# A change to a kernel

A Trainium2 kernel in raw Bass. Each change is traced through the code before it is run; then its result is given, and at the end why.

## The inputs

The reference program's inputs, by name, type and shape:

~~~text
L0_attn_hidden_states: float32 [4, 256, 512]
L0_attn_Wq: float32 [4096, 512]
L0_attn_bq: float32 [4096]
L0_attn_Wk: float32 [1024, 512]
L0_attn_bk: float32 [1024]
L0_attn_Wv: float32 [1024, 512]
L0_attn_bv: float32 [1024]
L0_attn_Wo: float32 [512, 4096]
L0_attn_M: float32 [8, 128, 128]
L0_attn_z: float32 [8, 128]
L0_ffn_W_base: float32 [512, 512]
L0_ffn_b_base: float32 [512]
L0_ffn_W_router: float32 [8, 512]
L0_ffn_A: float32 [8, 16, 512]
L0_ffn_B: float32 [8, 512, 16]
L1_attn_in_proj_w: float32 [18560, 512]
L1_attn_conv_w: float32 [10240, 1, 4]
L1_attn_conv_b: float32 [10240]
L1_attn_dt_bias: float32 [128]
L1_attn_A_log: float32 [128]
L1_attn_D: float32 [128]
L1_attn_norm_w: float32 [8192]
L1_attn_out_proj_w: float32 [512, 8192]
L1_ffn_W_up: float32 [512, 512]
L1_ffn_gate_w: float32 [4, 512]
L1_ffn_expert_bias: float32 [4]
L1_ffn_lora_A: float32 [4, 8, 512]
L1_ffn_lora_B: float32 [4, 512, 8]
~~~

## The kernel

This version passes the check below. Parts that the changes do not touch are left out, as marked.

~~~python
import concourse.bass as bass
import numpy as np
from concourse import mybir
from contextlib import ExitStack
F32 = mybir.dt.float32
F32R = mybir.dt.float32r
ALU = mybir.AluOpType
ACT = mybir.ActivationFunctionType
AX = mybir.AxisListType
P = 128
TOKENS, DIM = 1024, 512
NT = TOKENS // P
KT = DIM // P
HALF = 512
SEQS, CHUNKS = 4, 2
LN_EPS = 1e-5
AH, AG = 8, 4
DEN_EPS = 1e-6
SH, SP_, SG = 128, 64, 8
GH = SH // SG
UH = GH // 2
CT = UH * SP_ // P
INTER = SH * SP_
CONV_TILES = 2 + 2 * CT
PROJ_TILES = 2 + 4 * CT
TAPS = 4
PAR = CONV_TILES * (TAPS + 1) + 2 * 2 * CT
SSM_EPS = 1e-5
AW = 256
UNITS = SG * 2
UNIT = 2 * NT * UH + SEQS * UH
STEPS = 2 * NT
ORDER = [14, 10, 11, 15, 12, 13, 16, 17, 6, 0, 1, 7, 2, 3, 4, 5, 8, 9]
LEAD = 8
W_BUFS, WO_BUFS, ROW_BUFS = 3, CT, 4
def f(ap):
    return ap.bitcast(F32)
# ... lines 38 to 47 stand in the diff
        def sb(name, shape, dt=F32):
            return ctx.enter_context(nc.sbuf_tensor(name, shape, dt))
        x_saved = nc.dram_tensor("x_saved", (P, NT, DIM), F32, kind="Internal").ap()
        ncs_dram = nc.dram_tensor("ncs_rows", (NT, SH, P), F32, kind="Internal").ap()
        ecs_dram = nc.dram_tensor("ecs_rows", (SH, SEQS * P), F32, kind="Internal").ap()
        units_dram = nc.dram_tensor("units", (UNITS, P, UNIT), F32, kind="Internal").ap()
        bank = ctx.enter_context(nc.psum_tensor("bank", [P, 8, HALF], F32))
        ident = sb("ident", [P, P])
        xh = sb("xh", [P, KT, TOKENS], F32R)
        xl = sb("xl", [P, KT, TOKENS], F32R)
        w_bufs = sb("w_raw", [P, W_BUFS, KT, P]), sb("w_h", [P, 2, KT, P], F32R), sb("w_l", [P, 2, KT, P], F32R)
        x = sb("x", [P, NT, DIM])
        xdt = sb("xdt", [P, 2, UH * SP_])
        ssm_norm = Norm(nc, ctx, sems, "pn", x, ident, bank, xn=xdt)
# ... lines 62 to 81 stand in the diff
        def sb(name, shape, dt=F32):
            return ctx.enter_context(nc.sbuf_tensor(f"{tag}_{name}", shape, dt))
        def sem(name):
            return taken(nc, sems, (f"{tag}_{name}"))
        self.xn = sb("xn", [P, 2, DIM]) if xn is None else xn
        self.stats = sb("stats", [P, NT, 6])
        self.mv = sb("mv", [P, NT, 2])
        self.small = sb("small", [P, 6, NT])
        self.var_ready = sem("var_ready")
        self.sd_ready = sem("sd_ready")
        self.xn_ready = sem("xn_ready")
# ... lines 93 to 95 left out
        self.chain = sem("norm_chain")
    def statistics(self, nc, t):
        return nc.vector.bn_stats(self.stats[:, t, :], self.x[:, t, :])
def rsqrt_vector(nc, dve, link, small, sd_ready, waits=1):
    dve.wait_ge(sd_ready, waits)
    link(nc.vector.reciprocal(small[:, 2, :], small[:, 1, :]))
    link(nc.vector.tensor_tensor(small[:, 3, :], small[:, 2, :], small[:, 2, :], ALU.mult))
    link(nc.vector.tensor_tensor(small[:, 4, :], small[:, 3, :], small[:, 0, :], ALU.mult))
    link(nc.vector.tensor_scalar(small[:, 3, :], small[:, 4, :], -0.5, 1.5, ALU.mult, ALU.add))
    link(nc.vector.tensor_tensor(small[:, 5, :], small[:, 2, :], small[:, 3, :], ALU.mult))
def norm_vector(nc, dve, n, xh, xl, loaded=None):
    count = [0]
    def link(ins):
        count[0] += 1
        ins.then_inc(n.chain, 1)
        dve.wait_ge(n.chain, count[0])
# ... lines 112 to 117 left out
        last = nc.vector.bn_aggr(n.mv[:, t, :], n.stats[:, t, :])
# ... lines 119 to 121 left out
    link(nc.vector.scalar_tensor_tensor(out=n.small[:, 4, :], in0=n.mv[:, :, 0], scalar=-1.0,
                                        in1=n.small[:, 5, :], op0=ALU.mult, op1=ALU.mult))
    def normalise(t):
        if t >= 2:
            dve.wait_ge(n.turned, t - 1)
        nc.vector.tensor_scalar(n.xn[:, t % 2, :], n.x[:, t, :], n.small[:, 5, t:t + 1], n.small[:, 4, t:t + 1],
                                ALU.mult, ALU.add).then_inc(n.xn_ready, 1)
# ... lines 129 to 134 left out
        cols = slice(t * P, (t + 1) * P)
        nc.vector.tensor_tensor(xl[:, :, cols], n.bank[:, t % 2, :].rearrange("p (k c) -> p k c", k=KT),
                                f(xh[:, :, cols]), ALU.subtract).then_inc(n.lo_ready, 1)
def norm_scalar(nc, act, n, xh, between=None, after=None):
# ... lines 139 to 148 left out
def norm_tensor(nc, pe, n, after=None):
# ... lines 150 to 159 left out
def three_pass(nc, out, ah, al, bh, bl, first, last):
    nc.tensor.matmul(out, ah, bh, start=first, stop=False)
    nc.tensor.matmul(out, ah, bl, start=False, stop=False)
    return nc.tensor.matmul(out, al, bh, start=False, stop=last)
def attention_block(nc, sems, x, xh, xl, ident, bank, x_in, wq, bq, wo, mt, z, next_weights, next_norm):
    with ExitStack() as ctx:
        def sb(name, shape, dt=F32):
            return ctx.enter_context(nc.sbuf_tensor("a_" + name, shape, dt))
        def sem(name):
            return taken(nc, sems, ("a_" + name))
# ... lines 170 to 173 left out
        bq_sb = sb("bq", [P, AH])
        bq_neg = sb("bq_neg", [P, AH])
        z_sb = sb("z", [P, AH])
        mt_sb = sb("mt", [P, AH, P])
        wo_raw = sb("wo_raw", [P, 2, AG, DIM])
# ... lines 179 to 187 left out
        x_loaded = [sem(f"x_loaded{t}") for t in range(NT)]
# ... lines 189 to 206 left out
        out_done = sem("out_done")
        added = sem("added")
        chain = sem("chain")
# ... lines 210 to 297 left out
                def link(ins):
                    count[0] += 1
                    ins.then_inc(chain, 1)
                    dve.wait_ge(chain, count[0])
# ... lines 302 to 310 left out
                def add_out(h, t):
                    dve.wait_ge(out_done, h * NT + t + 1)
                    nc.vector.scalar_tensor_tensor(
                        out=x[:, t, :], in0=bank[:, 6 + t % 2, :], scalar=rden[:, h % 2, t:t + 1],
                        in1=x[:, t, :], op0=ALU.mult, op1=ALU.add).then_inc(added, 1)
# ... lines 316 to 380 left out
class ExpertWeights:
    def __init__(self, nc, ctx, sems, tag, w_base, w_a, w_router, w_b, bias, experts, rank):
        self.nc, self.sources = nc, (w_base, w_a, w_router, w_b, bias)
        self.experts, self.ER = experts, experts * rank
        def sb(name, shape, dt=F32):
            return ctx.enter_context(nc.sbuf_tensor(f"{tag}_{name}", shape, dt))
        self.base = [sb("wb_raw", [P, KT, DIM]), sb("wb_h", [P, KT, DIM], F32R), sb("wb_l", [P, KT, DIM], F32R)]
        self.a = [sb("wa_raw", [P, KT, AW]), sb("wa_h", [P, KT, AW], F32R), sb("wa_l", [P, KT, AW], F32R)]
        self.b = [sb("b_raw", [self.ER, DIM]), sb("b_h", [self.ER, DIM], F32R), sb("b_l", [self.ER, DIM], F32R)]
# ... lines 390 to 394 left out
    def pad(self, pool):
        self.nc.gpsimd.memset(self.a[0][:], 0.0).then_inc(self.pad_zeroed, 1)
    def load(self, sp):
        w_base, w_a, w_router, w_b, bias = self.sources
        ER, raw = self.ER, self.a[0]
        sp.wait_ge(self.pad_zeroed, 1)
        sp.dma_start(raw[:, :, 0:ER], w_a).then_inc(self.loaded, 16)
        sp.dma_start(raw[:, :, ER:ER + self.experts], w_router).then_inc(self.loaded, 16)
        sp.dma_start(self.b[0][:], w_b).then_inc(self.loaded, 16)
        sp.dma_start(self.bias[:], bias.to_broadcast([P, bias.shape[-1]])).then_inc(self.loaded, 16)
        sp.dma_start(self.base[0][:], w_base).then_inc(self.loaded, 16)
    def high(self, act):
        act.wait_ge(self.loaded, 80)
        for raw, hi, _ in (self.a, self.b, self.base):
            self.nc.scalar.activation(hi[:], raw[:], ACT.Copy).then_inc(self.w_hi, 1)
    def low(self, pool):
        for i, (raw, hi, lo) in enumerate((self.a, self.b, self.base)):
            pool.wait_ge(self.w_hi, i + 1)
            self.nc.gpsimd.tensor_tensor(lo[:], raw[:], f(hi[:]), ALU.subtract).then_inc(self.w_lo, 1)
def experts_block(nc, sems, tag, x, xh, xl, ident, bank, w, n, *, experts, rank, top2, scaling, split_low=False,
                  next_norm=None, out=None):
    ER = experts * rank
    wa_h, wa_l, wb_h, wb_l, b_h, b_l, bias_sb = *w.a[1:], *w.base[1:], *w.b[1:], w.bias
    with ExitStack() as ctx:
        def sb(name, shape, dt=F32):
            return ctx.enter_context(nc.sbuf_tensor(f"{tag}_{name}", shape, dt))
        def sem(name):
            return taken(nc, sems, (f"{tag}_{name}"))
        hl = sb("hl", [P, NT, ER + experts])
        rank_of = sb("rank_of", [P, experts])
        sel = sb("sel", [P, 6, NT, experts])
        m = sb("m", [P, 8, NT])
        hw = sb("hw", [P, NT, ER])
        hwt_h = sb("hwt_h", [ER, 2, HALF], F32R)
        hwt_l = sb("hwt_l", [ER, 2, HALF], F32R)
        rank_ready = sem("rank_ready")
        biased = sem("biased")
        a_done = sem("a_done")
        a_read = sem("a_read")
        logits_ready = sem("logits_ready")
        probs_ready = sem("probs_ready")
        hw_ready = sem("hw_ready")
        hw_turned = sem("hw_turned")
        hwt_hi = sem("hwt_hi")
        hwt_ready = sem("hwt_ready")
        out_done = sem("out_done")
        added = sem("added")
        stored = sem("stored")
        chain = sem("chain")
        with nc.Block() as block:
            @block.sync
            def _(sp):
                if out is not None:
                    for t in range(NT):
                        sp.wait_ge(added, t + 1)
                        sp.dma_start(out[t], x[:, t, :]).then_inc(stored, 16)
                    sp.wait_ge(stored, 16 * NT)
            @block.gpsimd
            def _(pool):
                if split_low:
                    w.low(pool)
                for e in range(experts):
                    last = nc.gpsimd.memset(rank_of[:, e:e + 1], float(experts - e))
                last.then_inc(rank_ready, 1)
                if top2:
                    pool.wait_ge(n.xn_ready, NT)
                    nc.gpsimd.tensor_tensor(x[:], x[:], bias_sb[:].unsqueeze(1).to_broadcast([P, NT, DIM]),
                                            ALU.add).then_inc(biased, 1)
            @block.scalar
            def _(act):
                def read_a(t):
                    if t >= 0:
                        act.wait_ge(a_done, t + 1)
                        nc.scalar.activation(hl[:, t, :], bank[:, 2 + t % 2, 0:ER + experts],
                                             ACT.Copy).then_inc(a_read, 1)
# ... lines 470 to 481 left out
                def link(ins):
                    count[0] += 1
                    ins.then_inc(chain, 1)
                    dve.wait_ge(chain, count[0])
# ... lines 486 to 542 left out
            def _(pe):
                def base(t):
                    pe.wait_ge(w.w_lo, 3)
                    if t >= 4:
                        pe.wait_ge(added, t - 3)
                    tok = slice(t * P, (t + 1) * P)
                    for k in range(KT):
                        three_pass(nc, bank[:, 4 + t % 4, :], xh[:, k, tok], xl[:, k, tok],
                                   wb_h[:, k, :], wb_l[:, k, :], k == 0, False)
# ... lines 552 to 573 left out
                for t in range(NT):
                    hf, cols = t // (NT // 2), slice(t % (NT // 2) * P, (t % (NT // 2) + 1) * P)
                    pe.wait_ge(hwt_ready, hf + 1)
                    three_pass(nc, bank[:, 4 + t % 4, :], hwt_h[:, hf, cols], hwt_l[:, hf, cols],
                               b_h[:], b_l[:], False, True).then_inc(out_done, 1)
                    if 4 <= t + 3 < NT:
                        base(t + 3)
def project_half(nc, bank, w_h, w_l, xh, xl, j, hf):
    cols = slice(hf * HALF, (hf + 1) * HALF)
    for k in range(KT):
# ... lines 584 to 591 stand in the diff
        return taken(nc, sems, ("m_" + name))
    CW = UH * P
    XW = UH * SP_
    CONV_PAR = CONV_TILES * (TAPS + 1)
    par_all = sb("par_all", [P, SG, PAR])
    par_conv = sb("par_conv", [P, CONV_PAR])
# ... lines 598 to 605 stand in the diff
    unit = sb("unit", [P, 2, UNIT])
    z_h = sb("z_h", [P, 2, CT, P], F32R)
# ... lines 608 to 611 left out
    sq_acc = sb("sq_acc", [P, NT, P])
    ones = sb("ones", [P, 1])
    zg = sb("zg", [P, CT, P])
    z_l = sb("z_l", [P, 2, CT, P], F32R)
    wo_raw = sb("wo_raw", [P, WO_BUFS, DIM])
    wo_h = sb("wo_h", [P, CT, DIM], F32R)
    wo_l = sb("wo_l", [P, CT, DIM], F32R)
# ... lines 619 to 627 stand in the diff
    packed = acc[:].rearrange("p t d -> p (t d)")[:, 0:UNITS * UNIT].rearrange("p (u c) -> p u c", u=UNITS)
    bias = sb("bias", [P, 1])
# ... lines 630 to 635 stand in the diff
    dt_split = sem("dt_split")
    dt_mm = sem("dt_mm")
# ... lines 638 to 642 left out
    chain = sem("chain")
# ... lines 644 to 649 left out
    x_stored = sem("x_stored")
# ... lines 651 to 661 left out
    w_split = sem("w_split")
# ... lines 663 to 669 left out
    proj_done = sem("proj_done")
# ... lines 671 to 673 left out
    gate_done = sem("gate_done")
# ... lines 675 to 693 left out
    sq_summed = sem("sq_summed")
    z_ready = sem("z_ready")
    zh_ready = sem("zh_ready")
    zl_ready = sem("zl_ready")
# ... lines 698 to 704 stand in the diff
    gate_index = {n: n - sum(is_conv[:n]) for n in range(TILES) if not is_conv[n]}
    CONVS, GATES = len(conv_index), len(gate_index)
    LEAD_CONVS, LEAD_GATES = sum(is_conv[:LEAD]), LEAD - sum(is_conv[:LEAD])
# ... lines 708 to 712 left out
    def at(g, s):
        return g * STEPS + (s + 1 + STEPS)
    def pair(g, s):
        return g * (STEPS // 2) + (s // 2 + 1 + STEPS // 2)
    def tile_at(g, m):
        return g * TILES + (m + 1 + TILES)
    def conv_at(g, m):
        return g * CONVS + ((m // TILES) * CONVS + conv_index[m % TILES] + 1 + CONVS)
    def gate_at(g, m):
        return g * GATES + ((m // TILES) * GATES + gate_index[m % TILES] + 1 + GATES)
# ... lines 723 to 732 left out
    def place(m):
# ... lines 734 to 737 left out
        return xc[:, half, j, :] if j < CT else gate[:, half, j - CT, :]
    def conv_par(m):
        j = ORDER[m % TILES]
        return (j if j < 2 + CT else j - CT) * (TAPS + 1)
    def both(m):
# ... lines 743 to 748 stand in the diff
            step(-1, s, "lead")
        for g in range(SG):
            kind = "first" if g == 0 else "last" if g == SG - 1 else "middle"
            for s in range(STEPS):
                step(g, s, kind)
    with nc.Block() as block:
        @block.sync
        def _(sp):
# ... lines 757 to 778 left out
            def load_e(g, s):
                g, s = g + s // STEPS, s % STEPS
                b, slot = s % NT // CHUNKS, s // 2 % 2
                for part in range(2):
                    sp.dma_start(e[part * SP_:(part + 1) * SP_, slot, :, :],
                                 ecs_units[g, s // NT, part, :, b].unsqueeze(0).to_broadcast([SP_, CT, P])
                                 ).then_inc(e_loaded[slot], 16)
            def load_unit(g, half):
# ... lines 787 to 792 stand in the diff
            sp.dma_start(bias[:], dt_bias).then_inc(bias_loaded, 16)
            sp.dma_start(alog[:], a_log).then_inc(bias_loaded, 16)
            sp.dma_start(par_all[:], par).then_inc(par_loaded, 16)
            sp.dma_start(x_saved, acc[:]).then_inc(x_stored, 16)
            for m in range(LEAD, LEAD + 2):
                sp.wait_ge(w_split, tile_at(-1, m))
# ... lines 799 to 801 left out
            def prepare(s):
# ... lines 803 to 810 left out
                if s == 14:
                    sp.wait_ge(exps_ready, 1)
                    sp.dma_start(ecs_dram, ecs[:].rearrange("p a b -> p (a b)")).then_inc(ecs_stored, 16)
                    sp.wait_ge(packed_ready, 3)
                    sp.dma_start(units_dram.rearrange("u p c -> p u c"), packed).then_inc(units_stored, 16)
                    sp.wait_ge(ecs_stored, 16)
                    load_e(0, 1)
                    load_e(0, 3)
# ... lines 819 to 824 stand in the diff
                        load_wo(g + half, 1 - half, k)
                if own(kind) and ahead(kind, s + ROW_BUFS):
                    sp.wait_ge(diag_done, at(g, s))
                    load_rows(g, s + ROW_BUFS)
# ... lines 829 to 833 left out
                if s % 2 == 1 and own(kind) and ahead(kind, s + 4):
                    sp.wait_ge(y_ready, at(g, s))
                    load_e(g, s + 4)
                if own(kind) and t == 3 and (half == 0 or kind != "last"):
# ... lines 838 to 843 stand in the diff
            nc.gpsimd.memset(causal[:], 1.0).then_inc(pool_built, 1)
            pool.wait_ge(pool_built, 1)
            nc.gpsimd.affine_select(out=causal[:], in_=causal[:], compare_op=ALU.is_ge, fill=0.0, base=0,
# ... lines 847 to 874 left out
            def step(g, s, kind):
# ... lines 876 to 879 left out
                if own(kind):
# ... lines 881 to 886 left out
                    pool.wait_ge(sq_pair, g * STEPS + (s + 1))
                    nc.gpsimd.tensor_tensor(sq_acc[:, t, :], sq_acc[:, t, :], ysq[:, 0, :],
                                            ALU.add).then_inc(sq_first, 1)
                    pool.wait_ge(sq_first, g * STEPS + (s + 1))
                    nc.gpsimd.tensor_tensor(sq_acc[:, t, :], sq_acc[:, t, :], ysq[:, 1, :],
# ... lines 892 to 898 stand in the diff
                act.wait_ge(w_loaded[m % W_BUFS], (g * (TILES // W_BUFS) + (m // W_BUFS + 5)) * 16)
                nc.scalar.activation(w_h[:, m % 2, :, :], w_raw[:, m % W_BUFS, :, :], ACT.Copy).then_inc(w_hi, 1)
            def evict(g, m):
                act.wait_ge(proj_done, tile_at(g, m))
# ... lines 903 to 965 left out
            def step(g, s, kind):
# ... lines 967 to 972 left out
                if own(kind) and t == 1:
                    for k in range(CT):
# ... lines 975 to 980 stand in the diff
                    nc.scalar.activation(cb_across[:], bank[:, 6, :].rearrange("p (b s) -> p b s", b=SEQS),
                                         ACT.Copy).then_inc(cb_across_ready, 1)
# ... lines 983 to 989 left out
                if own(kind):
                    act.wait_ge(y_ready, at(g, s))
                    act.wait_ge(sq_summed, at(g, s - 1))
                    nc.scalar.activation(ysq[:], y[:], ACT.Square).then_inc(sq_ready, 1)
                    act.wait_ge(z_ready, at(g, s))
                    act.wait_ge(out_done, at(g, s - 2))
                    nc.scalar.activation(z_h[:, s % 2, :, :], zg[:], ACT.Copy).then_inc(zh_ready, 1)
# ... lines 997 to 1003 stand in the diff
            def link(ins):
                count[0] += 1
                ins.then_inc(chain, 1)
                dve.wait_ge(chain, count[0])
# ... lines 1008 to 1070 left out
            def add_out(g, s):
                dve.wait_ge(out_done, at(g, s))
                dve.wait_ge(acc_zeroed, 1)
                nc.vector.tensor_tensor(acc[:, s % NT, :], acc[:, s % NT, :], bank[:, 7, :],
                                        ALU.add).then_inc(acc_added, 1)
# ... lines 1076 to 1097 left out
            def mask(g, s):
# ... lines 1099 to 1101 left out
                slot = mt[:, s % ROW_BUFS, :, :]
                nc.vector.tensor_tensor(slot, slot, cb[:, s % NT, :].unsqueeze(1).to_broadcast([P, UH, P]),
                                        ALU.mult).then_inc(mt_ready, 1)
            def step(g, s, kind):
# ... lines 1106 to 1111 stand in the diff
                    dve.wait_ge(conv_par_ready, g + 2)
# ... lines 1113 to 1130 left out
                if own(kind):
# ... lines 1132 to 1152 left out
                    dve.wait_ge(y_ready, at(g, s))
                    dve.wait_ge(zl_ready, at(g, s - 1))
                    if t == 0:
                        dve.wait_ge(gate_done, gate_at(g, half * LEAD - 1))
                    nc.vector.tensor_tensor(zg[:], y[:], gate[:, half, :, t * P:(t + 1) * P],
# ... lines 1158 to 1173 stand in the diff
                if hf == 0:
                    pe.wait_ge(w_split, tile_at(g, m))
# ... lines 1176 to 1211 left out
            def add_up(g, s):
                pe.wait_ge(zl_ready, at(g, s))
                pe.wait_ge(acc_added, at(g, s - 1))
                half, t = divmod(s, NT)
                if t == 0:
                    pe.wait_ge(wo_split, wo_at(g, half, CT - 1))
                for ct in range(CT):
                    last = three_pass(nc, bank[:, 7, :], z_h[:, s % 2, ct, :], z_l[:, s % 2, ct, :],
                                      wo_h[:, ct, :], wo_l[:, ct, :], ct == 0, ct == CT - 1)
                last.then_inc(out_done, 1)
# ... lines 1222 to 1260 left out
            def step(g, s, kind):
# ... lines 1262 to 1284 left out
                else:
                    for m in todo[:1]:
                        project(g, m, 0)
# ... lines 1288 to 1293 stand in the diff
                        project(g, m, 1)
                if s == STEPS - 2 and kind != "last":
                    pe.wait_ge(cb_ready, g * 2 + 3)
                    within(1).then_inc(cb_last_done, 1)
                    pe.wait_ge(xdt_ready, at(g, s + 1))
                    for b in range(SEQS):
                        first = b * CHUNKS * P
# ... lines 1301 to 1348 stand in the diff
    e, r, d = a.shape
    return [_by_contraction(w_base), _by_contraction(a.reshape(e * r, d)), _by_contraction(router),
            np.ascontiguousarray(b.transpose(0, 2, 1).reshape(e * r, -1)), bias.reshape(1, -1)]
def _layout(i):
    wq = i["L0_attn_Wq"].reshape(AH * AG, P, KT, P).transpose(0, 3, 2, 1)
    wo = i["L0_attn_Wo"].reshape(DIM, AH, AG, P).transpose(1, 3, 2, 0)
    w = i["L1_attn_in_proj_w"]
    tiles = w[:INTER * 2 + 2 * SG * P].reshape(-1, P, KT, P).transpose(0, 3, 2, 1)
    nx = INTER // P
    gates, xs = tiles[:nx].reshape(SG, 2 * CT, P, KT, P), tiles[nx:2 * nx].reshape(SG, 2 * CT, P, KT, P)
    bs, cs = tiles[2 * nx:2 * nx + SG, None], tiles[2 * nx + SG:, None]
    w_in = np.concatenate([bs, cs, xs[:, :CT], gates[:, :CT], xs[:, CT:], gates[:, CT:]], 1)
# ... lines 1361 to 1388 left out
    ffn = [[t[f"{tag}_{n}"] for n in ("base", "a", "router", "b", "bias")] for tag in ("f0", "f1")]
# ... lines 1390 to 1393 left out
~~~

## The check

Each version is built for the chip and then run in the instruction-level simulator with its race detector on. The run must end, and the outputs must be finite and agree with the reference within bounds. A version can fail by a data race, a semaphore race, a deadlock, NaN or inf, wrong values, a read of memory that it has not written, or a refusal by the build. The simulator fills memory that was never written with NaN and refuses most reads of bytes that still belong to an earlier tile.

## Change 1, to the kernel above

~~~diff
--- before.py
+++ after.py
@@ -38,10 +38,6 @@
 def taken(nc, sems, name):
     sems.append(nc.alloc_semaphore(name))
     return sems[-1]
-def give_back(nc, sems):
-    nc.clear_and_free_semaphores(list(sems))
-    nc.all_engine_barrier()
-    sems.clear()
 def mixer_kernel(nc, x_in, wq, bq, wo, mt, z, ffn0, ffn1, w_in, w_dt, par, dt_bias, a_log, w_out, out):
     sems = []
     with ExitStack() as ctx:
@@ -62,20 +58,14 @@
         with ExitStack() as inner:
             n = Norm(nc, inner, sems, "e0n", x, ident, bank)
             w = ExpertWeights(nc, inner, sems, "e0", *ffn0, experts=8, rank=16)
-            attention_block(nc, sems, x, xh, xl, ident, bank, x_in, wq, bq, wo, mt, z, w, n)
+            attention_sems = []
+            attention_block(nc, attention_sems, x, xh, xl, ident, bank, x_in, wq, bq, wo, mt, z, w, n)
+            nc.clear_and_free_semaphores(attention_sems)
             experts_block(nc, sems, "e0", x, xh, xl, ident, bank, w, n, experts=8, rank=16, top2=True,
                           scaling=2.0, next_norm=ssm_norm)
-        acc, ssum = x, sb("ssum", [P, NT])
         with ExitStack() as inner:
-            ssm_block(nc, inner, sems, ssm_norm, x_saved, ident, bank, acc, ssum, xh, xl, xdt, w_bufs, w_in, w_dt, par, dt_bias,
-                      a_log, w_out, ncs_dram, ecs_dram, units_dram)
-        give_back(nc, sems)
-        x = sb("x2", [P, NT, DIM])
-        w = ExpertWeights(nc, ctx, sems, "e1", *ffn1, experts=4, rank=8)
-        n = Norm(nc, ctx, sems, "e1n", x, ident, bank)
-        combine_block(nc, sems, x, x_saved, acc, ssum, w, n)
-        experts_block(nc, sems, "e1", x, xh, xl, ident, bank, w, n, experts=4, rank=8, top2=False, scaling=1.0,
-                      split_low=True, out=out)
+            ssm_block(nc, inner, sems, ssm_norm, x_saved, ident, bank, x, xh, xl, xdt, w_bufs, w_in, w_dt, par, dt_bias,
+                      a_log, w_out, ncs_dram, ecs_dram, units_dram, ffn1, out)
 class Norm:
     def __init__(self, nc, ctx, sems, tag, x, ident, bank, xn=None):
         self.x, self.ident, self.bank = x, ident, bank
@@ -584,8 +574,8 @@
         last = three_pass(nc, bank[:, 2 * (j % 2) + hf, :], w_h[:, j % 2, k, :], w_l[:, j % 2, k, :],
                           xh[:, k, cols], xl[:, k, cols], k == 0, k == KT - 1)
     return last
-def ssm_block(nc, ctx, sems, n, x_saved, ident, bank, acc, ssum, xh, xl, xdt, w_bufs, w_in, w_dt, par, dt_bias, a_log, w_out,
-              ncs_dram, ecs_dram, units_dram):
+def ssm_block(nc, ctx, sems, n, x_saved, ident, bank, acc, xh, xl, xdt, w_bufs, w_in, w_dt, par, dt_bias, a_log, w_out,
+              ncs_dram, ecs_dram, units_dram, ffn, out):
     def sb(name, shape, dt=F32):
         return ctx.enter_context(nc.sbuf_tensor("m_" + name, shape, dt))
     def sem(name):
@@ -598,8 +588,6 @@
     par_dn = sb("par_dn", [P, PAR - CONV_PAR])
     causal = sb("causal", [P, P])
     w_raw, w_h, w_l = w_bufs
-    xc = sb("xc", [P, 2, CT, TOKENS])
-    gate = sb("gate", [P, 2, CT, TOKENS])
     cb = sb("cb", [P, NT, P])
     cb_across = sb("cb_across", [P, SEQS, P])
     mt = sb("mt", [P, ROW_BUFS, UH, P])
@@ -619,9 +607,6 @@
     ncs_units = ncs_dram.rearrange("t (g u h) s -> g u t h s", g=SG, u=2)
     ecs_units = ecs_dram.rearrange("(g u c two) (b s) -> g u two c b s", g=SG, u=2, two=2, b=SEQS)
     unit_parts = units_dram.rearrange("(g u) p c -> g u p c", g=SG)
-    b_cm, c_cm = gate[:, 0, 2, :], gate[:, 0, 3, :]
-    positive, abs_exp, recip, square = (xc[:, 1, i, :] for i in range(CT))
-    series, dt_cm, adt, ncs = (gate[:, 1, i, :] for i in range(CT))
     ecs, end, ones_row = y, zg, cb_across[:, 0, :]
     dt_raw = ysq[:].rearrange("p c l -> p (c l)")
     dt_h, dt_l = (buf[:, 0, :].rearrange("p (k h) -> p k h", k=KT) for buf in (wo_h, wo_l))
@@ -630,6 +615,42 @@
     alog = sb("alog", [P, 1])
     a_pos = sb("a_pos", [P, 1])
     neg_last = sb("neg_last", [P, SEQS])
+    with ExitStack() as earlier:
+        xc = earlier.enter_context(nc.sbuf_tensor("m_xc", [P, 2, CT, TOKENS], F32))
+        gate = earlier.enter_context(nc.sbuf_tensor("m_gate", [P, 2, CT, TOKENS], F32))
+    xeh = sb("xeh", [P, NT, KT, P], F32R)
+    sb("second_xc", [P, CT, TOKENS])
+    xel = sb("xel", [P, NT, KT, P], F32R)
+    sb("second_gate", [P, CT, TOKENS])
+    b_cm, c_cm = gate[:, 0, 2, :], gate[:, 0, 3, :]
+    positive, abs_exp, recip, square = (xc[:, 1, i, :] for i in range(CT))
+    series, dt_cm, adt, ncs = (gate[:, 1, i, :] for i in range(CT))
+    w_base, w_a, w_router, w_b, e_bias = ffn
+    E_N, E_RANK = 4, 8
+    ER = E_N * E_RANK
+    xs = xc[:, 0, :, :].rearrange("p c t -> p (c t)").rearrange("p (t d) -> p t d", t=NT)
+    def weight_parts(flat):
+        wa = flat[:, 0:KT * AW].rearrange("p (k c) -> p k c", k=KT)
+        wb = flat[:, KT * AW:KT * (AW + DIM)].rearrange("p (k c) -> p k c", k=KT)
+        return wa, wb, flat[0:ER, KT * (AW + DIM):KT * (AW + DIM) + DIM]
+    wa_raw, wb_raw, b_raw = weight_parts(gate[:, 0, :, :].rearrange("p c t -> p (c t)"))
+    wa_h, wb_h, b_h = weight_parts(xh[:].rearrange("p k t -> p (k t)"))
+    wa_l, wb_l, b_l = weight_parts(xl[:].rearrange("p k t -> p (k t)"))
+    hwt_h = z_h[0:ER, :, :, :].rearrange("p a c l -> p a (c l)")
+    hwt_l = z_l[0:ER, :, :, :].rearrange("p a c l -> p a (c l)")
+    xn = wo_raw
+    spare = w_raw[:].rearrange("p a k c -> p (a k c)")
+    used = [0]
+    def small_part(size):
+        used[0] += size
+        return spare[:, used[0] - size:used[0]]
+    hl = small_part(NT * (ER + E_N)).rearrange("p (t c) -> p t c", t=NT)
+    hw = small_part(NT * ER).rearrange("p (t c) -> p t c", t=NT)
+    sel = small_part(3 * NT * E_N).rearrange("p (i t e) -> p i t e", i=3, t=NT)
+    best = small_part(2 * NT).rearrange("p (i t) -> p i t", i=2)
+    rank_of = small_part(E_N)
+    bias_sb = small_part(E_N)
+    csmall = small_part(6 * NT).rearrange("p (i t) -> p i t", i=6)
     dt_loaded = sem("dt_loaded")
     bias_loaded = sem("bias_loaded")
     dt_hi = sem("dt_hi")
@@ -698,7 +719,33 @@
     out_done = sem("out_done")
     acc_added = sem("acc_added")
     tap_chain = sem("tap_chain")
+    xs_loaded = [sem(f"xs_loaded{i}") for i in range(2)]
+    ew_loaded = sem("ew_loaded")
+    ew_padded = sem("ew_padded")
+    ew_hi = sem("ew_hi")
+    ew_lo = sem("ew_lo")
+    rank_ready = sem("rank_ready")
     ssum_done = sem("ssum_done")
+    cvar_ready = sem("cvar_ready")
+    csd_ready = sem("csd_ready")
+    crs_ready = sem("crs_ready")
+    scaled = sem("scaled")
+    combined = sem("combined")
+    nvar_ready = sem("nvar_ready")
+    nsd_ready = sem("nsd_ready")
+    xn_ready = sem("xn_ready")
+    xn_turned = sem("xn_turned")
+    xn_hi = sem("xn_hi")
+    xn_lo = sem("xn_lo")
+    a_done = sem("a_done")
+    a_read = sem("a_read")
+    hw_ready = sem("hw_ready")
+    hw_turned = sem("hw_turned")
+    hwt_hi = sem("hwt_hi")
+    hwt_ready = sem("hwt_ready")
+    lora_done = sem("lora_done")
+    added = sem("added")
+    stored = sem("stored")
     TILES = PROJ_TILES
     is_conv = [j < 2 + CT or 2 + 2 * CT <= j < 2 + 3 * CT for j in ORDER]
     conv_index = {n: sum(is_conv[:n]) for n in range(TILES) if is_conv[n]}
@@ -743,6 +790,11 @@
         return bank[:, 2 * (m % 2):2 * (m % 2) + 2, :]
     def spread(values):
         return values.unsqueeze(2).to_broadcast([P, UH, SP_])
+    LAST = SG - 1
+    HT = NT // 2
+    SSUM_AT = AW
+    def turn_bank(t):
+        return t % 2 if t < HT else (t + 1) % 2
     def run(step, prepare):
         for s in range(NT, STEPS):
             prepare(s)
@@ -787,6 +839,20 @@
                 sp.dma_start(unit[:, half, :], unit_parts[g, half]).then_inc(unit_loaded[half], 16)
             def load_wo(g, half, k):
                 sp.dma_start(wo_raw[:, k % WO_BUFS, :], w_out[g, half * CT + k]).then_inc(wo_loaded[k % WO_BUFS], 16)
+            def load_experts():
+                sp.wait_ge(z_ready, at(LAST, NT - 1))
+                sp.wait_ge(w_split, tile_at(LAST, LEAD - 1))
+                sp.dma_start(wa_raw[:, :, 0:ER], w_a).then_inc(ew_loaded, 16)
+                sp.dma_start(wa_raw[:, :, ER:ER + E_N], w_router).then_inc(ew_loaded, 16)
+                sp.dma_start(wb_raw, w_base).then_inc(ew_loaded, 16)
+                sp.dma_start(b_raw, w_b).then_inc(ew_loaded, 16)
+                sp.dma_start(bias_sb, e_bias.to_broadcast([P, E_N])).then_inc(ew_loaded, 16)
+            def load_residual():
+                sp.wait_ge(x_stored, 16)
+                sp.wait_ge(z_ready, at(LAST, NT - 1))
+                for hf in range(2):
+                    tiles = slice(hf * HT, (hf + 1) * HT)
+                    sp.dma_start(xs[:, tiles, :], x_saved[:, tiles, :]).then_inc(xs_loaded[hf], 16)
             sp.dma_start(dt_raw, w_dt.rearrange("p k h -> p (k h)")).then_inc(dt_loaded, 16)
             for m in range(LEAD, LEAD + W_BUFS):
                 load_tile(-1, m)
@@ -819,6 +885,10 @@
                     sp.wait_ge(units_stored, 16)
             def step(g, s, kind):
                 half, t = divmod(s, NT)
+                if kind == "last" and s == NT:
+                    load_experts()
+                if kind == "last" and s == NT + ROW_BUFS:
+                    load_residual()
                 if own(kind) and t == 2 and (half == 0 or kind != "last"):
                     for k in range(WO_BUFS):
                         sp.wait_ge(wo_split, wo_at(g, half, k))
@@ -838,6 +908,10 @@
                     sp.wait_ge(xdt_ready, at(g, NT * half))
                     load_unit(g + half, 1 - half)
             run(step, prepare)
+            for t in range(NT):
+                sp.wait_ge(added, t + 1)
+                sp.dma_start(out[t], acc[:, t, :]).then_inc(stored, 16)
+            sp.wait_ge(stored, 16 * NT)
         @block.gpsimd
         def _(pool):
             nc.gpsimd.memset(ones[:], 1.0)
@@ -892,7 +966,35 @@
                                             ALU.add).then_inc(sq_summed, 1)
                 if s % 2 == 1 and ahead(kind, s + 1):
                     to_chunk_end(g, s + 1)
+                if kind == "last" and s == NT:
+                    pool.wait_ge(z_ready, at(LAST, NT - 1))
+                    nc.gpsimd.memset(wa_raw[:, :, ER + E_N:AW], 0.0).then_inc(ew_padded, 1)
+                    pool.wait_ge(w_split, tile_at(LAST, LEAD - 1))
+                    for expert in range(E_N):
+                        last = nc.gpsimd.memset(rank_of[:, expert:expert + 1], float(E_N - expert))
+                    last.then_inc(rank_ready, 1)
+                if kind == "last" and NT + 2 <= s < NT + 6:
+                    (a_low if s < NT + 4 else base_low)((s - NT) % 2)
+                if kind == "last" and s == STEPS - 2:
+                    for t in range(3):
+                        add_residual(t)
+            def a_low(i):
+                pool.wait_ge(ew_hi, 1)
+                ks = slice(2 * i, 2 * i + 2)
+                nc.gpsimd.tensor_tensor(wa_l[:, ks, :], wa_raw[:, ks, :], f(wa_h[:, ks, :]), ALU.subtract).then_inc(ew_lo, 1)
+            def base_low(k):
+                pool.wait_ge(ew_hi, 2 + k // 2)
+                nc.gpsimd.tensor_tensor(wb_l[:, k, :], wb_raw[:, k, :], f(wb_h[:, k, :]), ALU.subtract).then_inc(ew_lo, 1)
+            def add_residual(t):
+                pool.wait_ge(xs_loaded[0], 16)
+                pool.wait_ge(scaled, t + 1)
+                nc.gpsimd.tensor_tensor(acc[:, t, :], acc[:, t, :], xs[:, t, :], ALU.add).then_inc(combined, 1)
             run(step, prepare)
+            add_residual(3)
+            base_low(2)
+            base_low(3)
+            pool.wait_ge(ew_hi, 4)
+            nc.gpsimd.tensor_tensor(b_l, b_raw, f(b_h), ALU.subtract).then_inc(ew_lo, 1)
         @block.scalar
         def _(act):
             def w_high(g, m):
@@ -975,6 +1077,8 @@
                         wo_high(g, half, k)
                 if ahead(kind, s + 2):
                     decay(g, s + 2)
+                if kind == "last" and s == STEPS - 3:
+                    root_of_sums(0)
                 if s == STEPS - 1 and kind != "last":
                     act.wait_ge(cb_across_done, g + 2)
                     act.wait_ge(off_done, pair(g, s))
@@ -997,7 +1101,62 @@
                 for m in LATE[s]:
                     if has_tile(kind, m):
                         silu(g, m)
+                if kind == "last" and s == NT + 1:
+                    act.wait_ge(ew_loaded, 80)
+                    act.wait_ge(ew_padded, 1)
+                    act.wait_ge(proj_done, tile_at(LAST, LEAD - 1))
+                    nc.scalar.activation(wa_h, wa_raw, ACT.Copy).then_inc(ew_hi, 1)
+                if kind == "last" and s in (NT + 2, NT + 3):
+                    ks = slice(2 * (s % 2), 2 * (s % 2) + 2)
+                    nc.scalar.activation(wb_h[:, ks, :], wb_raw[:, ks, :], ACT.Copy).then_inc(ew_hi, 1)
+                if kind == "last" and s == NT + 4:
+                    nc.scalar.activation(b_h, b_raw, ACT.Copy).then_inc(ew_hi, 1)
+                if kind == "last" and s == STEPS - 2:
+                    act.wait_ge(crs_ready, 1)
+                    for t in range(HT):
+                        nc.scalar.activation(acc[:, t, :], acc[:, t, :], ACT.Identity,
+                                             scale=csmall[:, 5, t:t + 1]).then_inc(scaled, 1)
+            def root_of_sums(hf):
+                act.wait_ge(cvar_ready, hf + 1)
+                tiles = slice(hf * HT, (hf + 1) * HT)
+                nc.scalar.activation(csmall[:, 1, tiles], csmall[:, 0, tiles], ACT.Sqrt).then_inc(csd_ready, 1)
+            def root_of_variance(hf):
+                act.wait_ge(nvar_ready, hf + 1)
+                tiles = slice(hf * HT, (hf + 1) * HT)
+                nc.scalar.activation(n.small[:, 1, tiles], n.small[:, 0, tiles], ACT.Sqrt).then_inc(nsd_ready, 1)
+            def high(t):
+                act.wait_ge(xn_turned, t + 1)
+                nc.scalar.activation(xeh[:, t, :, :], bank[:, turn_bank(t), :].rearrange("p (k c) -> p k c", k=KT),
+                                     ACT.Copy).then_inc(xn_hi, 1)
+            def read_a(t):
+                act.wait_ge(a_done, t + 1)
+                nc.scalar.activation(hl[:, t, :], bank[:, 2 + t % 2, 0:ER + E_N], ACT.Copy).then_inc(a_read, 1)
+            def lora_high(hf):
+                act.wait_ge(hw_turned, hf + 1)
+                act.wait_ge(out_done, at(LAST, STEPS - 1))
+                nc.scalar.activation(hwt_h[:, hf, :], bank[0:ER, hf, :], ACT.Copy).then_inc(hwt_hi, 1)
             run(step, prepare)
+            root_of_variance(0)
+            high(0)
+            root_of_sums(1)
+            high(1)
+            read_a(0)
+            high(2)
+            read_a(1)
+            high(3)
+            read_a(2)
+            read_a(3)
+            root_of_variance(1)
+            lora_high(0)
+            high(4)
+            high(5)
+            read_a(4)
+            high(6)
+            read_a(5)
+            high(7)
+            read_a(6)
+            read_a(7)
+            lora_high(1)
         @block.vector
         def _(dve):
             count = [0]
@@ -1106,6 +1265,8 @@
                 half, t = divmod(s, NT)
                 if behind(kind, s - 2):
                     add_out(g, s - 2)
+                if kind == "last" and s == STEPS - 3:
+                    variance_of_sums(0)
                 if s == NT and kind != "last":
                     nc.vector.tensor_copy(par_conv[:], par_all[:, bass.ds(g + 1, 1), 0:CONV_PAR].rearrange(
                         "p a b -> p (a b)")).then_inc(conv_par_ready, 1)
@@ -1158,16 +1319,117 @@
                                             ALU.mult).then_inc(z_ready, 1)
                 if ahead(kind, s + 2):
                     mask(g, s + 2)
+                if kind == "last" and s == STEPS - 3:
+                    sums_to_scale(0)
                 if s == STEPS - 1 and kind != "last":
                     times_dt(g, s + 1)
                 for m in LATE[s]:
                     if has_tile(kind, m):
                         taps(g, m)
+            def variance_of_sums(hf):
+                tiles = slice(hf * HT, (hf + 1) * HT)
+                dve.wait_ge(ssum_done, hf + 1)
+                dve.wait_ge(w_split, tile_at(LAST, LEAD - 1))
+                nc.vector.tensor_scalar(csmall[:, 0, tiles], bank[:, 2, SSUM_AT:][:, tiles], 1.0 / INTER, SSM_EPS,
+                                        ALU.mult, ALU.add).then_inc(cvar_ready, 1)
+            def sums_to_scale(hf):
+                tiles = slice(hf * HT, (hf + 1) * HT)
+                rsqrt_vector(nc, dve, link, csmall[:, :, tiles], csd_ready, hf + 1)
+                dve.sem_inc(crs_ready, 1)
+            def statistics(t):
+                dve.wait_ge(combined, t + 1)
+                return n.statistics(nc, t)
+            def variance(hf, last):
+                link(last)
+                for t in range(hf * HT, (hf + 1) * HT):
+                    last = nc.vector.bn_aggr(n.mv[:, t, :], n.stats[:, t, :])
+                link(last)
+                tiles = slice(hf * HT, (hf + 1) * HT)
+                nc.vector.tensor_scalar(n.small[:, 0, tiles], n.mv[:, tiles, 1], LN_EPS, None,
+                                        ALU.add).then_inc(nvar_ready, 1)
+            def variance_to_scale(hf):
+                tiles = slice(hf * HT, (hf + 1) * HT)
+                rsqrt_vector(nc, dve, link, n.small[:, :, tiles], nsd_ready, hf + 1)
+                link(nc.vector.scalar_tensor_tensor(out=n.small[:, 4, tiles], in0=n.mv[:, tiles, 0], scalar=-1.0,
+                                                    in1=n.small[:, 5, tiles], op0=ALU.mult, op1=ALU.mult))
+            def normalise(t):
+                if t >= HT:
+                    dve.wait_ge(xn_turned, t - HT + 1)
+                nc.vector.tensor_scalar(xn[:, t % HT, :], acc[:, t, :], n.small[:, 5, t:t + 1], n.small[:, 4, t:t + 1],
+                                        ALU.mult, ALU.add).then_inc(xn_ready, 1)
+            def low(t):
+                dve.wait_ge(xn_hi, t + 1)
+                dve.wait_ge(ew_lo, min(t + 1, 7))
+                nc.vector.tensor_tensor(xel[:, t, :, :], bank[:, turn_bank(t), :].rearrange("p (k c) -> p k c", k=KT),
+                                        f(xeh[:, t, :, :]), ALU.subtract).then_inc(xn_lo, 1)
+            def combine(t):
+                dve.wait_ge(xs_loaded[1], 16)
+                dve.wait_ge(acc_added, at(LAST, NT + t))
+                nc.vector.scalar_tensor_tensor(out=acc[:, t, :], in0=acc[:, t, :], scalar=csmall[:, 5, t:t + 1],
+                                               in1=xs[:, t, :], op0=ALU.mult, op1=ALU.add).then_inc(combined, 1)
+            def choose(hf):
+                tiles = slice(hf * HT, (hf + 1) * HT)
+                ranks = rank_of.unsqueeze(1).to_broadcast([P, HT, E_N])
+                p, marked, onehot = (sel[:, i, tiles, :] for i in range(3))
+                dve.wait_ge(a_read, (hf + 1) * HT)
+                dve.wait_ge(rank_ready, 1)
+                dve.wait_ge(ew_loaded, 80)
+                link(nc.vector.tensor_tensor(p, hl[:, tiles, ER:ER + E_N],
+                                             bias_sb.unsqueeze(1).to_broadcast([P, HT, E_N]), ALU.add))
+                link(nc.vector.tensor_reduce(best[:, 0, tiles], p, AX.X, ALU.max))
+                link(nc.vector.tensor_tensor(marked, p, best[:, 0, tiles].unsqueeze(2).to_broadcast([P, HT, E_N]),
+                                             ALU.is_equal))
+                link(nc.vector.tensor_tensor(marked, marked, ranks, ALU.mult))
+                link(nc.vector.tensor_reduce(best[:, 1, tiles], marked, AX.X, ALU.max))
+                link(nc.vector.tensor_tensor(onehot, ranks, best[:, 1, tiles].unsqueeze(2).to_broadcast([P, HT, E_N]),
+                                             ALU.is_equal))
+                for t in range(hf * HT, (hf + 1) * HT):
+                    nc.vector.tensor_tensor(hw[:, t, :].rearrange("p (e r) -> p e r", e=E_N),
+                                            hl[:, t, 0:ER].rearrange("p (e r) -> p e r", e=E_N),
+                                            sel[:, 2, t, :].unsqueeze(2).to_broadcast([P, E_N, E_RANK]),
+                                            ALU.mult).then_inc(hw_ready, 1)
+            def lora_low(hf):
+                dve.wait_ge(hwt_hi, hf + 1)
+                nc.vector.tensor_tensor(hwt_l[:, hf, :], bank[0:ER, hf, :], f(hwt_h[:, hf, :]),
+                                        ALU.subtract).then_inc(hwt_ready, 1)
+            def add_experts(t):
+                dve.wait_ge(lora_done, t + 1)
+                nc.vector.tensor_tensor(acc[:, t, :], acc[:, t, :], bank[:, 4 + t % 4, :], ALU.add).then_inc(added, 1)
             run(step, prepare)
-            add_out(SG - 1, STEPS - 2)
-            add_out(SG - 1, STEPS - 1)
-            dve.wait_ge(ssum_done, 1)
-            nc.vector.tensor_copy(ssum[:], bank[:, 3, 0:NT])
+            statistics(0)
+            statistics(1)
+            add_out(LAST, STEPS - 2)
+            statistics(2)
+            variance(0, statistics(3))
+            variance_to_scale(0)
+            for t in range(HT):
+                normalise(t)
+            add_out(LAST, STEPS - 1)
+            low(0)
+            variance_of_sums(1)
+            low(1)
+            sums_to_scale(1)
+            combine(4)
+            combine(5)
+            low(2)
+            combine(6)
+            low(3)
+            combine(7)
+            for t in range(HT, NT):
+                last = statistics(t)
+            variance(1, last)
+            choose(0)
+            variance_to_scale(1)
+            for t in range(HT, NT):
+                normalise(t)
+            lora_low(0)
+            for t in range(HT, NT):
+                low(t)
+                add_experts(t - HT)
+            choose(1)
+            lora_low(1)
+            for t in range(HT, NT):
+                add_experts(t)
         @block.tensor
         def _(pe):
             def project(g, m, hf):
@@ -1288,6 +1550,8 @@
                         project(g, m, 1)
                 if behind(kind, s - 1):
                     add_up(g, s - 1)
+                if kind == "last" and s == STEPS - 4:
+                    sums(0)
                 if s != STEPS - 1:
                     for m in todo[1:]:
                         project(g, m, 0)
@@ -1301,48 +1565,82 @@
                         last = nc.tensor.matmul(bank[:, 6, b * P:(b + 1) * P], b_cm[:, first:first + P],
                                                 c_cm[:, first + P:first + 2 * P], start=True, stop=True)
                     last.then_inc(cb_across_done, 1)
+            def sums(hf):
+                pe.wait_ge(sq_summed, at(LAST, NT + (hf + 1) * HT - 1))
+                pe.wait_ge(gate_done, gate_at(LAST, LEAD - 1))
+                for t in range(hf * HT, (hf + 1) * HT):
+                    last = nc.tensor.matmul(bank[:, 2, SSUM_AT + t:SSUM_AT + t + 1], sq_acc[:, t, :], ones[:],
+                                            start=True, stop=True)
+                last.then_inc(ssum_done, 1)
+            def turn_norm(t):
+                pe.wait_ge(xn_ready, t + 1)
+                if t == HT + 1:
+                    pe.wait_ge(hwt_ready, 1)
+                elif t >= 2:
+                    pe.wait_ge(xn_lo, t if t == HT else t - 1)
+                for k in range(KT):
+                    last = nc.tensor.transpose(bank[:, turn_bank(t), k * P:(k + 1) * P],
+                                               xn[:, t % HT, k * P:(k + 1) * P], ident[:])
+                last.then_inc(xn_turned, 1)
+            def products(t):
+                pe.wait_ge(xn_lo, t + 1)
+                pe.wait_ge(ew_lo, 2)
+                if t >= 2:
+                    pe.wait_ge(a_read, t - 1)
+                for k in range(KT):
+                    last = three_pass(nc, bank[:, 2 + t % 2, 0:AW], xeh[:, t, k, :], xel[:, t, k, :],
+                                      wa_h[:, k, :], wa_l[:, k, :], k == 0, k == KT - 1)
+                last.then_inc(a_done, 1)
+            def base(t):
+                pe.wait_ge(ew_lo, 6)
+                if t == 3:
+                    pe.wait_ge(acc_added, at(LAST, STEPS - 1))
+                if t >= HT:
+                    pe.wait_ge(added, t - HT + 1)
+                for k in range(KT):
+                    three_pass(nc, bank[:, 4 + t % 4, :], xeh[:, t, k, :], xel[:, t, k, :],
+                               wb_h[:, k, :], wb_l[:, k, :], k == 0, False)
+            def turn_lora(hf):
+                pe.wait_ge(hw_ready, (hf + 1) * HT)
+                pe.wait_ge(xn_lo, HT - 1 if hf == 0 else NT - 1)
+                for q in range(HT):
+                    last = nc.tensor.transpose(bank[0:ER, hf, q * P:(q + 1) * P], hw[:, hf * HT + q, :], ident[:])
+                last.then_inc(hw_turned, 1)
+            def lora(t):
+                hf, cols = t // HT, slice(t % HT * P, (t % HT + 1) * P)
+                pe.wait_ge(hwt_ready, hf + 1)
+                pe.wait_ge(ew_lo, 7)
+                three_pass(nc, bank[:, 4 + t % 4, :], hwt_h[:, hf, cols], hwt_l[:, hf, cols],
+                           b_h, b_l, False, True).then_inc(lora_done, 1)
             run(step, prepare)
-            add_up(SG - 1, STEPS - 1)
-            pe.wait_ge(sq_summed, at(SG - 1, STEPS - 1))
-            for t in range(NT):
-                last = nc.tensor.matmul(bank[:, 3, t:t + 1], sq_acc[:, t, :], ones[:], start=True, stop=True)
-            last.then_inc(ssum_done, 1)
-def combine_block(nc, sems, x, x_saved, acc, ssum, next_weights, next_norm):
-    with ExitStack() as ctx:
-        small = ctx.enter_context(nc.sbuf_tensor("c_small", [P, 6, NT], F32))
-        x_loaded = [taken(nc, sems, f"c_x_loaded{t}") for t in range(NT)]
-        var_ready = taken(nc, sems, ("c_var_ready"))
-        sd_ready = taken(nc, sems, ("c_sd_ready"))
-        chain = taken(nc, sems, ("c_chain"))
-        with nc.Block() as block:
-            @block.sync
-            def _(sp):
-                for t in range(NT):
-                    sp.dma_start(x[:, t, :], x_saved[:, t, :]).then_inc(x_loaded[t], 16)
-                next_weights.load(sp)
-            @block.gpsimd
-            def _(pool):
-                next_weights.pad(pool)
-            @block.scalar
-            def _(act):
-                act.wait_ge(var_ready, 1)
-                nc.scalar.activation(small[:, 1, :], small[:, 0, :], ACT.Sqrt).then_inc(sd_ready, 1)
-                next_weights.high(act)
-            @block.vector
-            def _(dve):
-                count = [0]
-                def link(ins):
-                    count[0] += 1
-                    ins.then_inc(chain, 1)
-                    dve.wait_ge(chain, count[0])
-                nc.vector.tensor_scalar(small[:, 0, :], ssum[:], 1.0 / INTER, SSM_EPS, ALU.mult,
-                                        ALU.add).then_inc(var_ready, 1)
-                rsqrt_vector(nc, dve, link, small, sd_ready)
-                for t in range(NT):
-                    dve.wait_ge(x_loaded[t], 16)
-                    link(nc.vector.scalar_tensor_tensor(out=x[:, t, :], in0=acc[:, t, :], scalar=small[:, 5, t:t + 1],
-                                                        in1=x[:, t, :], op0=ALU.mult, op1=ALU.add))
-                    next_norm.statistics(nc, t)
+            add_up(LAST, STEPS - 1)
+            sums(1)
+            turn_norm(0)
+            turn_norm(1)
+            products(0)
+            turn_norm(2)
+            products(1)
+            turn_norm(3)
+            products(2)
+            products(3)
+            for t in range(HT):
+                base(t)
+            turn_lora(0)
+            turn_norm(4)
+            for t in range(HT):
+                lora(t)
+            turn_norm(5)
+            products(4)
+            turn_norm(6)
+            products(5)
+            turn_norm(7)
+            products(6)
+            products(7)
+            for t in range(HT, NT):
+                base(t)
+            turn_lora(1)
+            for t in range(HT, NT):
+                lora(t)
 def _by_contraction(w):
     return np.ascontiguousarray(w.T.reshape(-1, P, w.shape[0]).transpose(1, 0, 2))
 def _experts(w_base, a, router, b, bias):
~~~

### Trace

1. Hunks in order.
- `give_back` goes. `attention_block` now takes `attention_sems`, and `nc.clear_and_free_semaphores(attention_sems)` follows with no barrier. `ssum`, `x2`, `combine_block` and the second `experts_block` call go.
- `ssm_block` gains `ffn` and `out`. `xc` and `gate` move into an `earlier` stack that closes, and `xeh`, `second_xc`, `xel`, `second_gate` follow.
- Views are placed over `xc`, `gate`, `xh`, `xl`, `z_h`, `z_l`, `wo_raw` and `w_raw`.
- About 26 semaphores are added.
- SP: `load_experts`, `load_residual` and the output stores.
- Pool: pad, ranks, low parts and residual add.
- ACT: high parts, scaling, roots, `high`, `read_a`, `lora_high`.
- DVE: sums, norm, `low`, `choose`, `add_experts`.
- PE: `sums`, `turn_norm`, `products`, `base`, `turn_lora`, `lora`, on banks 0 to 7.

2. Sizes. UH = 8 and CT = 4. `xc` and `gate` are each 2*4*1024*4 = 32 KiB per partition; `xeh`, `second_xc`, `xel` and `second_gate` are 16 KiB each. If freed space is reused in order, `xeh` lies on `xc[:, 0]` and `xel` on `gate[:, 0]`. `w_raw` holds 1536 floats. The small parts use 288+256+96+16+4+4+48 = 712, so they fit. The weight views use 1024+2048+512 = 3584 of 4096 floats.

3. Does `xel` overwrite raw weights too early? `xel[:, t]` covers 512 floats: t=0,1 lie on `wa_raw`, t=2..5 on `wb_raw[:, 0..3]`, t=6 on `b_raw`. `ew_lo` counts two for A, four for base and one for b, in that order. `low(t)` waits `ew_lo >= min(t + 1, 7)`, so t=0 waits 1, t=3 waits 4 and t=6 waits 7. Each Pool low also follows the ACT high that read those bytes, through `ew_hi`. Closed by `dve.wait_ge(ew_lo, min(t + 1, 7))`.

4. Does `xeh` overwrite a residual still needed? Both `xs` tile t and `xeh` tile t occupy floats t*512 onward. `high(t)` needs `xn_turned`, which needs `normalise(t)`, after statistics that wait `combined >= t + 1`. That increment comes from the read of `xs[:, t, :]`. Closed.

5. Are the reused buffers idle when refilled? `load_experts` waits `z_ready` at (7, 7), the last use of gate half 0 among the printed reads, and `w_split` at (7, 7) for `bias_sb` in `w_raw`. ACT writes `wa_h` over `xh` only after `proj_done`. Pool writes `wa_l` over `xl` after `ew_hi` 1, hence after the same wait. `xn` lies on `wo_raw`; DVE writes it after `add_out(LAST, STEPS - 2)`, and PE's `add_up` for half 1 waited `wo_split`. The omitted reads of `xc[:, 0]` cannot be checked here. The printed ones close.

6. Could the last group deadlock? PE issues `sums(0)` at s=12 and needs `sq_summed` through step 11. DVE at s=13 sets `cvar_ready`, ACT at s=13 sets `csd_ready`, DVE finishes `sums_to_scale(0)`, ACT at s=14 scales, and Pool at s=14 adds tiles 0..2. The tail: `high(0)`, `low(0)`, `variance_of_sums(1)`, `root_of_sums(1)`, `high(1)`, `low(1)`. Each waits on an item already issued before it. In the second half, `turn_norm(4)` needs `root_of_variance(1)`, which follows `read_a(3)`, and that only needs `products(3)`. `turn_norm(5)` needs `lora_low(0)`, which follows `normalise(7)`, needing `xn_turned` 4. No cycle.

7. Banks 0 and 1. `turn_bank` gives 0,1,0,1 and then 1,0,1,0. `turn_norm(2)` waits `xn_lo` 1 and `turn_norm(3)` waits 2. `turn_lora(0)` on bank 0 waits `xn_lo` 3, so tile 2 is read. `turn_norm(4)` on bank 1 waits 4. `turn_norm(5)` on bank 0 waits `hwt_ready` 1. `turn_norm(6)` waits 5, `turn_norm(7)` waits 6, and `turn_lora(1)` on bank 1 waits 7. All readers are covered. Bank 7: `base(3)` waits `acc_added` at the last step. Closed.

8. Bank 2. `sums(1)` writes `bank[:, 2, 260:264]`, and DVE reads it in `variance_of_sums(1)` through `bank[:, 2, SSUM_AT:][:, tiles]`. `products(0)` writes `bank[:, 2 + t % 2, 0:AW]`, which is bank 2, columns 0 to 255. Columns are disjoint, so the sums survive: a start flag clears bits, not data. The Trainium skill's PSUM page says two engines in one bank and quadrant at once collide even on disjoint columns, and that guarding must be by bank and quadrant (by bank is the simple version), not by address. So is the DVE read ordered before `products(0)`?

9. DVE issues `low(0)` and then `variance_of_sums(1)`. PE issues `sums(1)`, `turn_norm(0)`, `turn_norm(1)`, `products(0)`. The waits of `products(0)` are `xn_lo >= 1`, met by `low(0)`, and `ew_lo >= 2`, met long before. There is no `a_read` wait, since t = 0. `turn_norm(1)` waits `xn_ready` 2, from before `low(0)`. Nothing PE waits on comes after the variance read: `cvar_ready` 2 goes to ACT alone. When `low(0)` completes, PE may start its bank 2 matmuls exactly as DVE starts its bank 2 read. All 128 partitions are involved on both sides. This is an unordered same-bank access by two engines.

10. Does the first half have the same gap? `variance_of_sums(0)` reads bank 2 at s=13, and the next bank 2 write is `sums(1)`, after `add_up(LAST, STEPS - 1)`, which waits `zl_ready` of step 15. That follows the z product of step 15 in DVE's queue, later than the read. Closed, so the fault is confined to the second call.

11. Semaphore release. The removed helper cleared and then called `nc.all_engine_barrier()`. The new call has no barrier behind it, and `experts_block` allocates e.g. `chain` next. If a freed semaphore is handed out at once, DVE's `ins.then_inc(chain, 1)` and `dve.wait_ge(chain, count[0])` are not ordered with the clear. Whether the allocator reuses it at once, and whether the clear or the Block synchronises, is not printed. This stays possible, a semaphore race earlier in the run.

12. Other accesses. `add_residual` touches acc tiles 0..3 on Pool after `scaled`, and `combine` touches tiles 4..7 on DVE. GpSimd has no PSUM operand in any added line. Stores wait `added`. Selection reads `rank_of` and `bias_sb` after `rank_ready` and `ew_loaded` 80, which is five DMAs of 16. Closed.

13. Weighing. The bank 2 overlap between `variance_of_sums(1)` and `products(0)` follows from printed lines. The missing barrier depends on the allocator and could be met first. Values, space and liveness look sound. The forecast is a data race in the form of a PSUM bank conflict, with the semaphore race as the second candidate.

Verdict before the run: it fails with a data race (chance of passing: 30 in 100).

### Result

The version failed with a semaphore race.

~~~text
SemaphoreRace: PE (I-1484) increments semaphore 120:e0_a_done from 0 to 1 but is not ordered after Pool (I-1252), which cleared it: on hardware the increment may land before that and be discarded.
~~~

## Trying a fix

Step 11 found it. Pool (I-1252) is the clear in `nc.clear_and_free_semaphores(attention_sems)`. PE (I-1484) increments the recycled semaphore 120, now `e0_a_done`, from 0 to 1 unordered after it. A repair that orders every engine behind the clear cures this, so a barrier directly there is tried.

~~~diff
--- before.py
+++ after.py
@@ -62,4 +62,5 @@
             attention_block(nc, attention_sems, x, xh, xl, ident, bank, x_in, wq, bq, wo, mt, z, w, n)
             nc.clear_and_free_semaphores(attention_sems)
+            nc.all_engine_barrier()
             experts_block(nc, sems, "e0", x, xh, xl, ident, bank, w, n, experts=8, rank=16, top2=True,
                           scaling=2.0, next_norm=ssm_norm)
~~~

The barrier puts Pool's clear before every increment and wait that `experts_block` issues on recycled semaphores, for all engines. It adds no tile and no named semaphore, and no engine holds an open wait there. The main risk is the unordered bank 2 access of step 9, which touches disjoint columns; it is untouched here and could show next if the check guards by bank. Left-out reads of the reused buffers are a smaller risk. Chance of passing: 77 in 100.

The patched version failed with a data race.

~~~text
PsumBankConflict: PSUM bank conflict (core 0): PE WRITE(bank) and the earlier DVE READ(bank) both use PSUM bank 2, partitions 0-31, and nothing orders them: the earlier instruction is DVE instruction #1796 and engine PE is only synchronized with DVE instructions through #1795. Two engines may not access one 2048-byte PSUM bank within the same 32-partition quadrant at the same time, reads included and whether or not their bytes overlap (here partitions 0-127 on DVE and 0-127 on PE): the bank is one single-ported RAM per partition and the hardware does not arbitrate. On trn2 the NEFF runs to completion and NRT reports TRAINIUM_NC_ERROR_TYPE_PSUM_COLLISION (NRT_EXEC_COMPLETED_WITH_ERR, code 1004), a colliding read can return corrupted data and a colliding Activation or DVE write is mostly dropped; measured for every pairing of a PE write, an Activation read or write and a DVE read or write in one block, clean across quadrants and across banks. Order the two with a semaphore wait, or put them on different banks. (neuron-cc's scheduler fences such pairs, in a pass concourse does not run; 
~~~

### A second try, on top of the first

The first fault is gone: the barrier ended the report on semaphore 120, and the bank 2 overlap of steps 8 and 9 now shows. DVE #1796 is likely the read in `variance_of_sums(1)` and #1795 `low(0)`. PE in `products(0)` waits `xn_lo` 1, which `low(0)` gives, so PE is synchronized only through #1795 and may write columns 0 to 255 while DVE reads 260 to 263. The message's tail is cut. The change set this off by issuing `low(0)` before `variance_of_sums(1)`. The two are ordered if the read precedes an increment that `products(0)` already waits for. Swapping the two calls supplies that without a new semaphore. At the other added bank reuses the printed waits already cover the readers.

~~~diff
--- before.py
+++ after.py
@@ -1407,6 +1407,6 @@
                 normalise(t)
             add_out(LAST, STEPS - 1)
+            variance_of_sums(1)
             low(0)
-            variance_of_sums(1)
             low(1)
             sums_to_scale(1)
~~~

With the swap, `xn_lo` 1 comes from an instruction behind the bank 2 read in DVE's queue, so `products(0)` is ordered after both. The new risk is a deadlock, since `low(0)` now stands behind `ssum_done` 2. PE issues `sums(1)` before `turn_norm(0)`, and its waits need only work of the last steps, so no cycle arises. A further hidden fault in left-out accesses to the reused buffers is the remaining doubt. Chance of passing: 87 in 100.

The patched version passed the check.

The run confirms both repairs together; the barrier alone was run, but the swap not without it, and nothing ran on a chip. The patch cures both faults. The try calls it new that `low(0)` stands behind `ssum_done` 2, but `low(0)` already followed `sums(1)`: it needs `xn_hi` 1 and so `turn_norm(0)`, which PE issues after `sums(1)`. `pe.wait_ge(cvar_ready, 2)` in `products(0)` would also order the read. That waits cover all "other added bank reuses" partly guesses at left-out lines, such as ACT's in `evict`.

## Why change 1 failed

The first rule comes from the message: a later increment must be ordered after the clear of its semaphore. Before the change the attention semaphores stayed in `sems` through `experts_block`, and `give_back` cleared them only after `ssm_block`, with a barrier behind the clear.

The second rule is that two engines need an order on one PSUM bank and quadrant even where their columns are disjoint, as the second message and the Trainium skill's PSUM page say. Before the change the sums went to bank 3 as the last matmuls of their block, so no later matmul of that block could meet the read.

A chip could be harmed. By the first message an increment may be discarded, which would leave ACT short in `act.wait_ge(a_done, t + 1)`. By the second, the read of the sums can return corrupted data, and the run ends with code 1004. Neither was run on a chip.

The trace in hindsight. Step 11 named the right call and the right missing barrier, then left it as "possible", and step 13 ranked the PSUM conflict above it. It was assumed that immediate reuse might not happen. The printed code argued otherwise: freeing just before `experts_block` allocates serves to recycle numbers, and the deleted `give_back` followed the same clear with `nc.all_engine_barrier()`. The experts' block also precedes `ssm_block`, so this fault would be met first.

Steps 8 and 9 hold as a second fault. The first run ended before reaching it; the run with the barrier reported it, and the patched version passed once the two calls were swapped. Step 13 was thus right about the bank, and right that the missing barrier "could be met first", but wrong to forecast the bank conflict ahead of it.

Step 1 counts about 26 new semaphores; the hunk adds 27.

To carry over. When a change clears and frees semaphores just before another block allocates, check that a barrier or other waits order every later increment of a recycled semaphore after the clear, or that the next allocation comes before the free. Rank such a fault by when its block runs, ahead of faults in later blocks. Then mend the later fault as well: a run that stops at the first one says nothing of the second.
